# Decoder layer: hierarchical gated attention, cross-attention and top-two expert feed-forward

A Trainium2 kernel in raw Bass, and a series of changes to it. Each change is traced through the code, then its result is given.

The kernel takes the batch in `NG` groups of four sequences, and each engine runs its own queue: group 0, a loop over `i` from 1 to `NG - 1`, and a closing section (the sync engine has opening loads in place of group 0 and unrolls its last pass). Pass `i` computes the `H` attention heads of group `i` and, in `pre` and one `tail_piece` per head, the output projection, cross-attention and expert feed-forward of the group before. The tensor engine's tail products alternate between the PSUM banks `tail0` and `tail1`: `tail_mm` counts fills, `tail_free` counts drains, and `fills(i, f)` gives how many fills of that bank precede fill `f`. The scalar and vector engines drain the banks, gpsimd computes reciprocal roots, and the sync engine issues the loads and stores. All order between engines comes from explicit semaphore waits, so every wait needs its increment to come from work that is not queued behind that wait.

## The inputs

The reference program's inputs, by name, type and shape:

~~~text
x: float32 [16, 128, 256]
ctx_1024: float32 [16, 128, 256]
L0_attn_Wq: float32 [256, 1024]
L0_attn_Wk: float32 [256, 1024]
L0_attn_Wv: float32 [256, 1024]
L0_attn_Wg: float32 [256, 1024]
L0_attn_Wo: float32 [1024, 256]
L0_xattn_W: float32 [256, 256]
L0_ffn_gate_w: float32 [8, 256]
L0_ffn_down_w: float32 [8, 64, 256]
L0_ffn_down_b: float32 [8, 64]
L0_ffn_up_w: float32 [8, 256, 64]
L0_ffn_up_b: float32 [8, 256]
~~~

## The kernel

This version passes the check below.

~~~python
from contextlib import ExitStack
import numpy as np
import concourse.bass as bass
from concourse import mybir
P = 128
F32 = mybir.dt.float32
I32 = mybir.dt.int32
U32 = mybir.dt.uint32
ALU = mybir.AluOpType
ACT = mybir.ActivationFunctionType
AX = mybir.AxisListType.X
LN_EPS = 1e-5
NORM_EPS = 1e-12
TOPW_EPS = 1e-8
LEVELS = 7
BLOCK = 32
OUTER = LEVELS - 1
INNER = 5
def shape_constants(sequences):
    ident = np.eye(P, dtype=np.float32)
    s = np.arange(P)[:, None] % BLOCK
    t = np.arange(BLOCK)[None, :]
    owned = [s == t] + [((s >> (l + 1)) == (t >> (l + 1))) & ((s >> l) % 2 == 0) & ((t >> l) % 2 == 1)
                        for l in range(INNER)]
    owned = np.stack([np.tile(m, (1, sequences)) for m in owned], axis=1).astype(np.float32)
    experts = np.broadcast_to(np.arange(8, dtype=np.float32), (P, 8)).copy()
    return ident, owned, experts
def decoder_kernel(nc, x, ctx, ctxT, wq, wk, wv, wg, wo, xwT, gateT, downT, down_b, up, up_b,
                   ident_c, owned_c, experts_c, out):
    B, T, D = x.shape
    H = wq.shape[1] // P
    KC = D // P
    GB = 4
    NG = B // GB
    N = GB * T
    E = gateT.shape[1]
    EJ = downT.shape[1] // P
    assert T == P and D == 256 and N == 512 and E == 8
    with ExitStack() as stack:
        def sb(name, shape, dt=F32):
            return stack.enter_context(nc.sbuf_tensor(name, shape, dt))
        def bank(name):
            return stack.enter_context(nc.psum_tensor(name, [P, 512], F32))
        def sem(name):
            return stack.enter_context(nc.semaphore(name))
        wq_sb, wk_sb, wv_sb, wg_sb = (sb(n, [P, KC, H * P]) for n in ("wq_sb", "wk_sb", "wv_sb", "wg_sb"))
        wo_sb = sb("wo_sb", [P, H, D])
        xw_sb = sb("xw_sb", [P, KC, D])
        gate_sb = sb("gate_sb", [P, KC, E])
        down_sb = sb("down_sb", [P, KC, EJ * P])
        downb_sb = sb("downb_sb", [P, EJ])
        up_sb = sb("up_sb", [P, EJ, D])
        upb_sb = sb("upb_sb", [E, D])
        ident = sb("ident", [P, P])
        N_IN = GB * BLOCK
        owned = sb("owned", [P, 1 + INNER, N_IN])
        experts = sb("experts", [P, E])
        ones = sb("ones", [P, 2])
        scratch = sb("scratch", [P, 1])
        pool_scratch = sb("pool_scratch", [P, 1])
        neg_half = sb("neg_half", [P, 8])
        x_next = sb("x_next", [P, GB, D])
        x_res = sb("x_res", [P, GB, D])
        ctx_sb = sb("ctx_sb", [P, GB, D])
        ctxT_sb = sb("ctxT_sb", [P, KC, GB, T])
        stats = sb("stats", [P, GB, 6])
        mean_var = sb("mean_var", [P, GB, 2])
        var_eps = sb("var_eps", [P, GB])
        rstd = sb("rstd", [P, GB])
        xn = sb("xn", [P, GB, D])
        xnT = sb("xnT", [P, KC, N])
        alpha = sb("alpha", [P, 2, N])
        q_raw = sb("q_raw", [P, 2, N])
        qk_dec = sb("qk_dec", [P, 2, 2, N])
        squares = sb("squares", [P, 2, N])
        spans = sb("spans", [P, N])
        norm_sq = sb("norm_sq", [P, 2, GB])
        rnorm = sb("rnorm", [P, 2, 2, GB])
        v_sb = sb("v_sb", [P, 2, GB, P])
        by_level = sb("by_level", [P, 1 + INNER, GB, BLOCK])
        blocks = sb("blocks", [P, GB, BLOCK])
        attnT = sb("attnT", [P, GB, T])
        o_sb = sb("o_sb", [P, GB, P])
        oT_sb = sb("oT_sb", [P, H, N])
        x_mid = sb("x_mid", [P, GB, D])
        xnT2 = sb("xnT2", [P, KC, N])
        projT = sb("projT", [P, KC, GB, T])
        neg_max = sb("neg_max", [P, GB])
        probs = sb("probs", [P, GB, T])
        prob_sum = sb("prob_sum", [P, GB])
        prob_rsum = sb("prob_rsum", [P, GB])
        probsT = sb("probsT", [P, GB, T])
        pooled = sb("pooled", [P, KC * GB])
        logits = sb("logits", [P, GB, E])
        gate_max = sb("gate_max", [P, GB])
        gate_exp = sb("gate_exp", [P, GB, E])
        gate_sum = sb("gate_sum", [P, GB])
        top_val = sb("top_val", [P, GB, 8])
        top_idx = sb("top_idx", [P, GB, 8], U32)
        top_num = sb("top_num", [P, GB, 8])
        is_first = sb("is_first", [P, GB, E])
        is_second = sb("is_second", [P, GB, E])
        top_sum = sb("top_sum", [P, GB])
        weight = sb("weight", [P, GB, E])
        weight_col = sb("weight_col", [P, EJ, GB])
        weightT = sb("weightT", [E, GB, T])
        hidden = sb("hidden", [P, EJ, N])
        out_sb = sb("out_sb", [P, GB, D])
        bank_q, bank_k, bank_gv, bank_lo, bank_hi, bank_o, tail0, tail1 = (
            bank(n) for n in ("bank_q", "bank_k", "bank_gv", "bank_lo", "bank_hi", "bank_o", "tail0", "tail1"))
        tails = (tail0, tail1)
        w_in, c_in, x_in, ctx_in, out_done = (sem(n) for n in ("w_in", "c_in", "x_in", "ctx_in", "out_done"))
        consts_set = sem("consts_set")
        g_mm, q_mm, k_mm, v_mm, norm_mm, level_mm, o_mm, oT_mm = (
            sem(n) for n in ("g_mm", "q_mm", "k_mm", "v_mm", "norm_mm", "level_mm", "o_mm", "oT_mm"))
        tail_mm = (sem("tail_mm0"), sem("tail_mm1"))
        tail_free = (sem("tail_free0"), sem("tail_free1"))
        alpha_set, q_set, k_set, oT_set, attnT_set = (
            sem(n) for n in ("alpha_set", "q_set", "k_set", "oT_set", "attnT_set"))
        gate_exp_set = sem("gate_exp_set")
        level0_set, decayed, span_set, masked, blocks_set, norm_sq_set, v_set, o_set = (
            sem(n) for n in ("level0_set", "decayed", "span_set", "masked", "blocks_set", "norm_sq_set", "v_set", "o_set"))
        ln_stat, ln_var, ln_out = sem("ln_stat"), sem("ln_var"), sem("ln_out")
        ln_rstd, rnorm_set, x_res_set = sem("ln_rstd"), sem("rnorm_set"), sem("x_res_set")
        row_stat, max_set, pooled_set, gate_max_set, logits_set, small, weighted = (
            sem(n) for n in ("row_stat", "max_set", "pooled_set", "gate_max_set", "logits_set", "small", "weighted"))
        (WO0, WO1, PROJ0, PROJ1, XT0, XT1, X2T0, X2T1, SCORES, PT, AV0, AV1, X3T0, X3T1,
         GATE, H0, H1, H2, H3, WT, UP0, UP1) = range(22)
        def fills(i, f):
            if isinstance(i, int) and i == 0:
                return 0
            return 11 * i - 10 + f // 2 - (1 if isinstance(i, int) and i == NG and f > XT1 else 0)
        def norms_done(i, k):
            if isinstance(i, int) and i == 0:
                return 0
            return 3 * i - 2 + k - (1 if isinstance(i, int) and i == NG else 0)
        def positive(engine, s, value):
            if not isinstance(value, int) or value > 0:
                engine.wait_ge(s, value)
        def view(tensor, start, dims):
            whole = tensor[:]
            return bass.AP(whole.tensor, whole.offset + start, [list(whole.ap[0])] + dims)
        N_W, N_C = 16 * 11, 16 * 3
        block = stack.enter_context(nc.Block())
        @block.sync
        def _(sp):
            def load_x(i):
                sp.dma_start(x_next[:], x[bass.ts(i, GB)].rearrange("b t d -> t b d")).then_inc(x_in, 16)
            def load_ctx(i):
                for c in range(KC):
                    sp.dma_start(ctxT_sb[:, c], ctxT[bass.ts(i, GB), P * c:P * c + P].rearrange("b p t -> p b t")
                                 ).then_inc(ctx_in, 16)
            def load_ctx2(i):
                sp.dma_start(ctx_sb[:], ctx[bass.ts(i, GB)].rearrange("b t d -> t b d")).then_inc(ctx_in, 16)
            load_x(0)
            for dst, src in ((ident, ident_c), (owned, owned_c), (experts, experts_c)):
                sp.dma_start(dst[:], src).then_inc(c_in, 16)
            for dst, src in ((wg_sb, wg), (wq_sb, wq), (wk_sb, wk), (wv_sb, wv)):
                sp.dma_start(dst[:], src.rearrange("(c p) n -> p c n", p=P)).then_inc(w_in, 16)
            load_ctx(0)
            load_ctx2(0)
            sp.dma_start(wo_sb[:], wo.rearrange("(h p) n -> p h n", p=P)).then_inc(w_in, 16)
            for dst, src in ((xw_sb, xwT), (gate_sb, gateT), (down_sb, downT)):
                sp.dma_start(dst[:], src.rearrange("(c p) n -> p c n", p=P)).then_inc(w_in, 16)
            sp.dma_start(downb_sb[:], down_b).then_inc(w_in, 16)
            sp.dma_start(up_sb[:], up.rearrange("(j p) n -> p j n", p=P)).then_inc(w_in, 16)
            sp.dma_start(upb_sb[:], up_b).then_inc(w_in, 16)
            sp.wait_ge(ln_out, 1)
            sp.wait_ge(x_res_set, 1)
            load_x(1)
            def store(i):
                for f in (UP0, UP1):
                    sp.wait_ge(tail_free[f % 2], fills(i, f) + 1)
                sp.dma_start(out[bass.ts(i - 1, GB)].rearrange("b t d -> t b d"), out_sb[:]).then_inc(out_done, 16)
            def body(i, last):
                sp.wait_ge(tail_mm[1], fills(i, PROJ1) + 1)
                load_ctx(i)
                if not last:
                    sp.wait_ge(x_res_set, i + 1)
                    sp.wait_ge(ln_out, norms_done(i, 0) + 1)
                    load_x(i + 1)
                sp.wait_ge(tail_mm[1], fills(i, AV1) + 1)
                load_ctx2(i)
                store(i)
            with sp.Fori(1, NG - 1) as i:
                body(i, False)
            body(NG - 1, True)
            store(NG)
            sp.wait_ge(out_done, 16 * NG)
        @block.gpsimd
        def _(pool):
            nc.gpsimd.memset(neg_half[:], -0.5)
            nc.gpsimd.memset(ones[:], 1.0)
            nc.gpsimd.memset(attnT[:], 0.0).then_inc(consts_set, 1)
            pool.wait_ge(consts_set, 1)
            def ln_power(i, k):
                pool.wait_ge(ln_var, norms_done(i, k) + 1)
                positive(pool, ln_out, norms_done(i, k))
                nc.gpsimd.tensor_tensor(rstd[:], var_eps[:], neg_half[:, 0:GB], ALU.pow).then_inc(ln_rstd, 1)
            def keep_x(i):
                pool.wait_ge(x_in, 16 * (i + 1))
                if not (isinstance(i, int) and i == 0):
                    for f in (WO0, WO1):
                        pool.wait_ge(tail_free[f], fills(i, f) + 1)
                nc.gpsimd.tensor_tensor(pool_scratch[:], neg_half[:, 0:1], neg_half[:, 0:1], ALU.mult)
                nc.gpsimd.tensor_copy(x_res[:], x_next[:]).then_inc(x_res_set, 1)
            def reciprocal_norms(n, par):
                pool.wait_ge(norm_sq_set, n + 1)
                if not (isinstance(n, int) and n < 2):
                    pool.wait_ge(v_set, n - 1)
                    pool.wait_ge(o_set, n - 1)
                nc.gpsimd.tensor_tensor(rnorm[:, par].rearrange("p a b -> p (a b)"),
                                        norm_sq[:].rearrange("p a b -> p (a b)"), neg_half[:],
                                        ALU.pow).then_inc(rnorm_set, 1)
            def body(i, tail):
                ln_power(i, 0)
                keep_x(i)
                if tail:
                    ln_power(i, 1)
                reciprocal_norms(i * H, 0)
                for h in range(H):
                    if tail and h == 4:
                        ln_power(i, 2)
                    if h < H - 1:
                        reciprocal_norms(i * H + h + 1, (h + 1) % 2)
            body(0, False)
            with pool.Fori(1, NG) as i:
                body(i, True)
            ln_power(NG, 1)
            ln_power(NG, 2)
        @block.scalar
        def _(act):
            def head_in(n, par):
                act.wait_ge(g_mm, n + 1)
                if not (isinstance(n, int) and n < 2):
                    act.wait_ge(level_mm, LEVELS * (n - 1))
                nc.scalar.activation(alpha[:, par], bank_gv[:], ACT.Sigmoid).then_inc(alpha_set, 1)
                act.wait_ge(q_mm, n + 1)
                positive(act, norm_mm, n)
                nc.scalar.copy(q_raw[:, par], bank_q[:])
                nc.scalar.activation(squares[:, 0], bank_q[:], ACT.Square).then_inc(q_set, 1)
                act.wait_ge(k_mm, n + 1)
                nc.scalar.copy(qk_dec[:, par, 1], bank_k[:])
                nc.scalar.activation(squares[:, 1], bank_k[:], ACT.Square).then_inc(k_set, 1)
            def oT_out(n, h):
                act.wait_ge(oT_mm, n + 1)
                nc.scalar.copy(oT_sb[:, h], bank_o[:]).then_inc(oT_set, 1)
            def expand(n):
                positive(act, o_mm, n)
                act.wait_ge(level_mm, LEVELS * (n + 1))
                outer = bank_o[:].rearrange("p (b t) -> p b t", b=GB)
                for r in range(3):
                    lo, t0 = BLOCK * r, BLOCK * (r + 1) if r != 1 else 2 * BLOCK
                    nc.scalar.copy(attnT[lo:lo + BLOCK, :, t0:T], outer[lo:lo + BLOCK, :, t0:T])
                act.wait_ge(blocks_set, n + 1)
                for r in range(T // BLOCK):
                    lo = BLOCK * r
                    last = nc.scalar.copy(attnT[lo:lo + BLOCK, :, lo:lo + BLOCK], blocks[lo:lo + BLOCK])
                last.then_inc(attnT_set, 1)
            def pre(i, heads, tail):
                if tail:
                    for f in (PROJ0, PROJ1):
                        act.wait_ge(tail_mm[f % 2], fills(i, f) + 1)
                        nc.scalar.copy(projT[:, f % 2].rearrange("p b t -> p (b t)"),
                                       tails[f % 2][:]).then_inc(tail_free[f % 2], 1)
                if heads:
                    for f in (XT0, XT1):
                        act.wait_ge(tail_mm[f % 2], fills(i, f) + 1)
                        nc.scalar.copy(xnT[:, f % 2], tails[f % 2][:]).then_inc(tail_free[f % 2], 1)
            def gelu(i, f):
                j = f - H0
                act.wait_ge(tail_mm[f % 2], fills(i, f) + 1)
                nc.scalar.activation(hidden[:, j], tails[f % 2][:], ACT.Gelu,
                                     bias=downb_sb[:, j:j + 1]).then_inc(tail_free[f % 2], 1)
            def tail_piece(i, s):
                if s == 1 or s == 5:
                    for f in (X2T0, X2T1) if s == 1 else (X3T0, X3T1):
                        act.wait_ge(tail_mm[f % 2], fills(i, f) + 1)
                        nc.scalar.copy(xnT2[:, f % 2], tails[f % 2][:]).then_inc(tail_free[f % 2], 1)
                if s == 2:
                    act.wait_ge(max_set, i)
                    for b in range(GB):
                        last = nc.scalar.activation(probs[:, b], tail0[:, T * b:T * b + T], ACT.Exp,
                                                    bias=neg_max[:, b:b + 1], accum_out=prob_sum[:, b:b + 1])
                    last.then_inc(tail_free[0], 1)
                if s == 3:
                    act.wait_ge(tail_mm[1], fills(i, PT) + 1)
                    nc.scalar.copy(probsT[:].rearrange("p b t -> p (b t)"), tail1[:]).then_inc(tail_free[1], 1)
                if s == 6:
                    act.wait_ge(logits_set, i)
                    nc.scalar.activation(gate_exp[:], logits[:], ACT.Exp).then_inc(gate_exp_set, 1)
                    gelu(i, H0)
                if s == 7:
                    gelu(i, H3)
            def late_piece(i, s):
                if s == 6:
                    gelu(i, H1)
                    gelu(i, H2)
            def body(i, tail):
                pre(i, True, tail)
                head_in(i * H, 0)
                for h in range(H):
                    n = i * H + h
                    if h < H - 1:
                        head_in(n + 1, (h + 1) % 2)
                    if h > 0:
                        oT_out(n - 1, h - 1)
                    if tail:
                        tail_piece(i, h)
                    expand(n)
                    if tail:
                        late_piece(i, h)
                oT_out(i * H + H - 1, H - 1)
            act.wait_ge(consts_set, 1)
            body(0, False)
            act.wait_ge(w_in, N_W)
            with act.Fori(1, NG) as i:
                body(i, True)
            pre(NG, False, True)
            for s in range(H):
                tail_piece(NG, s)
                late_piece(NG, s)
        @block.vector
        def _(dve):
            def wait_first(s, value):
                dve.wait_ge(s, value)
                nc.vector.memset(scratch[:], 0.0)
            def layernorm(i, k, src):
                base = norms_done(i, k)
                for b in range(GB):
                    last = nc.vector.bn_stats(stats[:, b], src[:, b])
                last.then_inc(ln_stat, 1)
                wait_first(ln_stat, 2 * base + 1)
                for b in range(GB):
                    last = nc.vector.bn_aggr(mean_var[:, b], stats[:, b])
                last.then_inc(ln_stat, 1)
                dve.wait_ge(ln_stat, 2 * base + 2)
                nc.vector.tensor_scalar(var_eps[:], mean_var[:, :, 1], LN_EPS, None, ALU.add).then_inc(ln_var, 1)
                dve.wait_ge(ln_rstd, base + 1)
                if k == 1 and not (isinstance(i, int) and i == NG):
                    dve.wait_ge(tail_mm[1], fills(i, XT1) + 1)
                elif k == 2:
                    dve.wait_ge(tail_mm[1], fills(i, X2T1) + 1)
                for b in range(GB):
                    last = nc.vector.tensor_scalar(xn[:, b], src[:, b], mean_var[:, b, 0:1], rstd[:, b:b + 1],
                                                   ALU.subtract, ALU.mult)
                last.then_inc(ln_out, 1)
            def q_decayed(n, par):
                dve.wait_ge(q_set, n + 1)
                dve.wait_ge(alpha_set, n + 1)
                if not (isinstance(n, int) and n < 2):
                    dve.wait_ge(level_mm, LEVELS * (n - 1))
                nc.vector.tensor_tensor(qk_dec[:, par, 0], q_raw[:, par], alpha[:, par], ALU.mult).then_inc(level0_set, 1)
            def decay(n, par, l):
                w = 2 ** (l - 1)
                m = N // (2 * w)
                src = spans if l > 1 else alpha
                off = (0 if l > 1 else par * N) + (0 if l < 3 else 2 * (N // 2 - N // 2 ** (l - 1)))
                pair = view(qk_dec, par * 2 * N + w, [[N - w, 2], [2 * w, m], [1, w]])
                other = view(src, off, [[1, 2], [2, m], [0, w]])
                dve.wait_ge(level_mm, LEVELS * n + l)
                dve.wait_ge(k_set, n + 1) if l == 1 else dve.wait_ge(span_set, 5 * n + l - 1)
                dve.wait_ge(level0_set, n + 1) if l == 1 else dve.wait_ge(decayed, OUTER * n + l - 1)
                nc.vector.tensor_tensor(pair, pair, other, ALU.mult).then_inc(decayed, 1)
                if l < LEVELS - 1:
                    to = 2 * (N // 2 - N // 2 ** l)
                    nc.vector.tensor_tensor(spans[:, to:to + m], view(src, off, [[2, m]]),
                                            view(src, off + 1, [[2, m]]), ALU.mult).then_inc(span_set, 1)
            def mask(n, half):
                slots = slice(0, 4) if half == 0 else slice(4, 6)
                of_bank = (bank_lo, bank_hi)[half][:, 0:(4 if half == 0 else 2) * N_IN]
                dve.wait_ge(level_mm, LEVELS * n + (3 if half == 0 else 5))
                nc.vector.tensor_tensor(by_level[:, slots].rearrange("p l b t -> p l (b t)"),
                                        of_bank.rearrange("p (l m) -> p l m", m=N_IN),
                                        owned[:, slots], ALU.mult).then_inc(masked, 1)
                if half == 1:
                    dve.wait_ge(masked, 2 * n + 2)
                    positive(dve, attnT_set, n)
                    nc.vector.tensor_reduce(blocks[:].rearrange("p b t -> p (b t)"),
                                            by_level[:].rearrange("p l b t -> p (b t) l"), AX,
                                            ALU.add).then_inc(blocks_set, 1)
            def squares_in(n):
                dve.wait_ge(norm_mm, n + 1)
                positive(dve, rnorm_set, n)
                nc.vector.tensor_scalar(norm_sq[:].rearrange("p a b -> p (a b)"), bank_k[:, 0:2 * GB],
                                        NORM_EPS * NORM_EPS, None, ALU.max).then_inc(norm_sq_set, 1)
            def v_scaled(n, par):
                dve.wait_ge(v_mm, n + 1)
                dve.wait_ge(rnorm_set, n + 1)
                if not (isinstance(n, int) and n < 2):
                    dve.wait_ge(o_mm, n - 1)
                nc.vector.tensor_tensor(v_sb[:, par], bank_gv[:].rearrange("p (b v) -> p b v", b=GB),
                                        rnorm[:, par, 1].unsqueeze(2).broadcast_to([P, GB, P]),
                                        ALU.mult).then_inc(v_set, 1)
            def o_scaled(n, par):
                dve.wait_ge(o_mm, n + 1)
                positive(dve, oT_mm, n)
                nc.vector.tensor_tensor(o_sb[:], bank_o[:].rearrange("p (b v) -> p b v", b=GB),
                                        rnorm[:, par, 0].unsqueeze(2).broadcast_to([P, GB, P]),
                                        ALU.mult).then_inc(o_set, 1)
            SMALL = 11
            def softmaxed_gate(i):
                base = SMALL * (i - 1)
                count = [0]
                def link(ins, plain=False):
                    ins.then_inc(small, 1)
                    count[0] += 1
                    (wait_first if plain else dve.wait_ge)(small, base + count[0])
                def wide(a):
                    return a.unsqueeze(2).broadcast_to([P, GB, E])
                dve.wait_ge(gate_exp_set, i)
                link(nc.vector.tensor_reduce(gate_sum[:], gate_exp[:], AX, ALU.add))
                link(nc.vector.reciprocal(gate_sum[:], gate_sum[:]))
                link(nc.vector.tensor_tensor(gate_exp[:], gate_exp[:], wide(gate_sum[:]), ALU.mult), True)
                for b in range(GB):
                    ins = nc.vector.max(top_val[:, b], gate_exp[:, b])
                link(ins, True)
                for b in range(GB):
                    ins = nc.vector.max_index(top_idx[:, b], top_val[:, b], gate_exp[:, b])
                link(ins)
                link(nc.vector.tensor_copy(top_num[:], top_idx[:]))
                every = experts[:].unsqueeze(1).broadcast_to([P, GB, E])
                nc.vector.tensor_tensor(is_first[:], every, top_num[:, :, 0:1].broadcast_to([P, GB, E]), ALU.is_equal)
                nc.vector.tensor_tensor(is_second[:], every, top_num[:, :, 1:2].broadcast_to([P, GB, E]), ALU.is_equal)
                link(nc.vector.tensor_tensor(top_sum[:], top_val[:, :, 0], top_val[:, :, 1], ALU.add))
                nc.vector.tensor_scalar(top_sum[:], top_sum[:], TOPW_EPS, None, ALU.add)
                link(nc.vector.tensor_tensor(is_first[:], is_first[:], is_second[:], ALU.add))
                nc.vector.reciprocal(top_sum[:], top_sum[:])
                link(nc.vector.tensor_tensor(weight[:], gate_exp[:], is_first[:], ALU.mult))
                link(nc.vector.tensor_tensor(weight[:], weight[:], wide(top_sum[:]), ALU.mult))
                pairs = weight[:].rearrange("p b (j e) -> p j b e", e=2)
                nc.vector.tensor_copy(weight_col[0:64], pairs[0:64, :, :, 0])
                link(nc.vector.tensor_copy(weight_col[64:P], pairs[64:P, :, :, 1]))
                assert count[0] == SMALL
            def tail_piece(i, s):
                if s == 0:
                    dve.wait_ge(x_res_set, i)
                    for f in (WO0, WO1):
                        dve.wait_ge(tail_mm[f], fills(i, f) + 1)
                        nc.vector.tensor_tensor(x_mid[:, 2 * f:2 * f + 2],
                                                tails[f][:].rearrange("p (b d) -> p b d", b=2),
                                                x_res[:, 2 * f:2 * f + 2], ALU.add).then_inc(tail_free[f], 1)
                    for f in (WO0, WO1):
                        dve.wait_ge(tail_free[f], fills(i, f) + 1)
                    layernorm(i, 1, x_mid)
                if s == 2:
                    dve.wait_ge(tail_mm[0], fills(i, SCORES) + 1)
                    nc.vector.tensor_reduce(prob_rsum[:], tail0[:].rearrange("p (b t) -> p b t", b=GB), AX,
                                            ALU.max).then_inc(row_stat, 1)
                    dve.wait_ge(row_stat, 2 * (i - 1) + 1)
                    nc.vector.tensor_scalar(neg_max[:], prob_rsum[:], -1.0, None, ALU.mult).then_inc(max_set, 1)
                if s == 4:
                    dve.wait_ge(tail_free[0], fills(i, SCORES) + 1)
                    nc.vector.reciprocal(prob_rsum[:], prob_sum[:]).then_inc(row_stat, 1)
                    dve.wait_ge(row_stat, 2 * (i - 1) + 2)
                    for f in (AV0, AV1):
                        dve.wait_ge(tail_mm[f % 2], fills(i, f) + 1)
                        for m in range(2):
                            b = 2 * (f - AV0) + m
                            ins = nc.vector.scalar_tensor_tensor(
                                out=x_mid[:, b], in0=tails[f % 2][:, D * m:D * m + D], scalar=prob_rsum[:, b:b + 1],
                                in1=x_mid[:, b], op0=ALU.mult, op1=ALU.add)
                        ins.then_inc(tail_free[f % 2], 1)
                    for f in (AV0, AV1):
                        dve.wait_ge(tail_free[f % 2], fills(i, f) + 1)
                    layernorm(i, 2, x_mid)
                if s == 5:
                    dve.wait_ge(tail_free[1], fills(i, X3T1) + 1)
                    nc.vector.tensor_reduce(pooled[:], xnT2[:].rearrange("p c (b t) -> p (c b) t", b=GB), AX,
                                            ALU.add).then_inc(pooled_set, 1)
                if s == 6:
                    dve.wait_ge(tail_mm[0], fills(i, GATE) + 1)
                    nc.vector.tensor_scalar(logits[:].rearrange("p b e -> p (b e)"), tail0[:, 0:GB * E], 1.0 / T, None,
                                            ALU.mult).then_inc(tail_free[0], 1)
                    dve.wait_ge(tail_free[0], fills(i, GATE) + 1)
                    nc.vector.tensor_reduce(gate_max[:], logits[:], AX, ALU.max).then_inc(gate_max_set, 1)
                    dve.wait_ge(gate_max_set, i)
                    nc.vector.tensor_tensor(logits[:], logits[:], gate_max[:].unsqueeze(2).broadcast_to([P, GB, E]),
                                            ALU.subtract).then_inc(logits_set, 1)
                if s == 7:
                    for j in range(EJ):
                        f = H0 + j
                        dve.wait_ge(tail_free[f % 2], fills(i, f) + 1)
                        ins = nc.vector.tensor_tensor(
                            hidden[:, j].rearrange("p (b t) -> p b t", b=GB),
                            hidden[:, j].rearrange("p (b t) -> p b t", b=GB),
                            weight_col[:, j].unsqueeze(2).broadcast_to([P, GB, T]), ALU.mult)
                    ins.then_inc(weighted, 1)
            def late_piece(i, s):
                if s == 6:
                    softmaxed_gate(i)
                if s == 7:
                    dve.wait_ge(tail_mm[1], fills(i, WT) + 1)
                    nc.vector.tensor_copy(weightT[:].rearrange("e b t -> e (b t)"), tail1[0:E, :]).then_inc(tail_free[1], 1)
                    if not (isinstance(i, int) and i == 1):
                        dve.wait_ge(out_done, 16 * (i - 1))
                    for f in (UP0, UP1):
                        k = f - UP0
                        dve.wait_ge(tail_mm[k], fills(i, f) + 1)
                        nc.vector.tensor_tensor(out_sb[:, 2 * k:2 * k + 2],
                                                tails[k][:].rearrange("p (b d) -> p b d", b=2),
                                                x_mid[:, 2 * k:2 * k + 2], ALU.add).then_inc(tail_free[k], 1)
            def head_start(n, par):
                squares_in(n)
                v_scaled(n, par)
            def body(i, tail):
                dve.wait_ge(x_in, 16 * (i + 1))
                layernorm(i, 0, x_next)
                if tail:
                    tail_piece(i, 0)
                q_decayed(i * H, 0)
                head_start(i * H, 0)
                for h in range(H):
                    n, par = i * H + h, h % 2
                    decay(n, par, 1)
                    decay(n, par, 2)
                    if h > 0:
                        o_scaled(n - 1, 1 - par)
                    if tail and h > 0:
                        tail_piece(i, h)
                    decay(n, par, 3)
                    if h < H - 1:
                        q_decayed(n + 1, 1 - par)
                    decay(n, par, 4)
                    mask(n, 0)
                    decay(n, par, 5)
                    decay(n, par, 6)
                    mask(n, 1)
                    if h < H - 1:
                        head_start(n + 1, 1 - par)
                    if tail:
                        late_piece(i, h)
                o_scaled(i * H + H - 1, (H - 1) % 2)
            dve.wait_ge(c_in, N_C)
            body(0, False)
            with dve.Fori(1, NG) as i:
                body(i, True)
            for s in range(H):
                tail_piece(NG, s)
                late_piece(NG, s)
        @block.tensor
        def _(pe):
            mm = nc.tensor.matmul
            def project(w, dst, h):
                for c in range(KC):
                    last = mm(dst[:], w[:, c, P * h:P * h + P], xnT[:, c], start=(c == 0), stop=(c == KC - 1))
                return last
            def project_g(n, h):
                positive(pe, v_set, n)
                project(wg_sb, bank_gv, h).then_inc(g_mm, 1)
            def project_q(n, h):
                positive(pe, q_set, n)
                project(wq_sb, bank_q, h).then_inc(q_mm, 1)
            def project_k(n, h):
                positive(pe, norm_sq_set, n)
                project(wk_sb, bank_k, h).then_inc(k_mm, 1)
            def project_v(n, h):
                pe.wait_ge(alpha_set, n + 1)
                for b in range(GB):
                    for c in range(KC):
                        last = mm(bank_gv[:, P * b:P * b + P], xnT[:, c, T * b:T * b + T], wv_sb[:, c, P * h:P * h + P],
                                  start=(c == 0), stop=(c == KC - 1))
                last.then_inc(v_mm, 1)
            def norms(n):
                pe.wait_ge(q_set, n + 1)
                pe.wait_ge(k_set, n + 1)
                for a in range(2):
                    for b in range(GB):
                        last = mm(bank_k[:, GB * a + b:GB * a + b + 1], squares[:, a, T * b:T * b + T], ones[:, 0:1],
                                  start=True, stop=True)
                last.then_inc(norm_mm, 1)
            def block_products(dst, slot, left, right):
                for b in range(GB):
                    for r in range(T // BLOCK):
                        at = T * b + BLOCK * r
                        to = slot * GB * BLOCK + b * BLOCK
                        last = mm(dst[BLOCK * r:BLOCK * r + BLOCK, to:to + BLOCK], left[:, at:at + BLOCK],
                                  right[:, at:at + BLOCK], start=True, stop=True)
                return last
            def level(n, par, l):
                q, k = qk_dec[:, par, 0], qk_dec[:, par, 1]
                if l > 0:
                    pe.wait_ge(decayed, OUTER * n + l)
                if l == 0:
                    pe.wait_ge(level0_set, n + 1)
                    pe.wait_ge(k_set, n + 1)
                    pe.wait_ge(q_set, n + 1)
                    positive(pe, masked, 2 * n)
                    block_products(bank_lo, 0, k, q_raw[:, par])
                    last = block_products(bank_lo, 1, k, q)
                elif l < 3:
                    last = block_products(bank_lo, l + 1, k, q)
                elif l < INNER:
                    last = block_products(bank_hi, l - 3, k, q)
                else:
                    if l == INNER:
                        positive(pe, oT_set, n)
                    w = 2 ** l
                    for b in range(GB):
                        for s in range(0, T, 2 * w):
                            at = T * b + s
                            last = mm(bank_o[s:s + w, at + w:at + 2 * w], k[:, at:at + w], q[:, at + w:at + 2 * w],
                                      start=True, stop=True)
                last.then_inc(level_mm, 1)
            def attend(n, par):
                pe.wait_ge(attnT_set, n + 1)
                pe.wait_ge(v_set, n + 1)
                for b in range(GB):
                    last = mm(bank_o[:, P * b:P * b + P], attnT[:, b], v_sb[:, par, b], start=True, stop=True)
                last.then_inc(o_mm, 1)
            def attend_transposed(n):
                pe.wait_ge(o_set, n + 1)
                for b in range(GB):
                    last = nc.tensor.transpose(bank_o[:, P * b:P * b + P], o_sb[:, b], ident[:])
                last.then_inc(oT_mm, 1)
            def fill(i, f):
                positive(pe, tail_free[f % 2], fills(i, f))
                return tails[f % 2]
            def transposed(i, f0):
                for c in range(KC):
                    dst = fill(i, f0 + c)
                    for b in range(GB):
                        last = nc.tensor.transpose(dst[:, T * b:T * b + T], xn[:, b, P * c:P * c + P], ident[:])
                    last.then_inc(tail_mm[(f0 + c) % 2], 1)
            def pre(i, heads, tail):
                if tail:
                    pe.wait_ge(ctx_in, 16 * (KC + 1) * i)
                    pe.wait_ge(oT_set, H * i)
                    for f in (WO0, WO1):
                        dst = fill(i, f)
                        for m in range(2):
                            b = 2 * f + m
                            for h in range(H):
                                last = mm(dst[:, D * m:D * m + D], oT_sb[:, h, T * b:T * b + T], wo_sb[:, h],
                                          start=(h == 0), stop=(h == H - 1))
                        last.then_inc(tail_mm[f], 1)
                    for f in (PROJ0, PROJ1):
                        j = f - PROJ0
                        dst = fill(i, f)
                        for c in range(KC):
                            last = mm(dst[:], xw_sb[:, c, P * j:P * j + P], ctxT_sb[:, c].rearrange("p b t -> p (b t)"),
                                      start=(c == 0), stop=(c == KC - 1))
                        last.then_inc(tail_mm[j], 1)
                if heads:
                    pe.wait_ge(ln_out, norms_done(i, 0) + 1)
                    transposed(i, XT0)
                    pe.wait_ge(tail_free[1], fills(i, XT1) + 1)
                    pe.wait_ge(tail_free[0], fills(i, XT0) + 1)
            def tail_piece(i, s):
                if s == 0:
                    pe.wait_ge(ln_out, norms_done(i, 1) + 1)
                    transposed(i, X2T0)
                if s == 1:
                    pe.wait_ge(tail_free[0], fills(i, X2T0) + 1)
                    pe.wait_ge(tail_free[1], fills(i, X2T1) + 1)
                    dst = fill(i, SCORES)
                    for b in range(GB):
                        for c in range(KC):
                            last = mm(dst[:, T * b:T * b + T], xnT2[:, c, T * b:T * b + T], projT[:, c, b],
                                      start=(c == 0), stop=(c == KC - 1))
                    last.then_inc(tail_mm[0], 1)
                if s == 2:
                    pe.wait_ge(tail_free[0], fills(i, SCORES) + 1)
                    dst = fill(i, PT)
                    for b in range(GB):
                        last = nc.tensor.transpose(dst[:, T * b:T * b + T], probs[:, b], ident[:])
                    last.then_inc(tail_mm[1], 1)
                if s == 3:
                    pe.wait_ge(tail_free[1], fills(i, PT) + 1)
                    for f in (AV0, AV1):
                        dst = fill(i, f)
                        for m in range(2):
                            b = 2 * (f - AV0) + m
                            last = mm(dst[:, D * m:D * m + D], probsT[:, b], ctx_sb[:, b], start=True, stop=True)
                        last.then_inc(tail_mm[f % 2], 1)
                if s == 4:
                    pe.wait_ge(ln_out, norms_done(i, 2) + 1)
                    transposed(i, X3T0)
                if s == 5:
                    pe.wait_ge(pooled_set, i)
                    dst = fill(i, GATE)
                    for b in range(GB):
                        for c in range(KC):
                            last = mm(dst[:, E * b:E * b + E],
                                      pooled[:, GB * c + b:GB * c + b + 1].broadcast_to([P, P]), gate_sb[:, c],
                                      start=(c == 0), stop=(c == KC - 1))
                    last.then_inc(tail_mm[0], 1)
                if s == 5 or s == 6:
                    for f in (H0,) if s == 5 else (H1, H2, H3):
                        j = f - H0
                        dst = fill(i, f)
                        for c in range(KC):
                            last = mm(dst[:], down_sb[:, c, P * j:P * j + P], xnT2[:, c], start=(c == 0),
                                      stop=(c == KC - 1))
                        last.then_inc(tail_mm[f % 2], 1)
                if s == 7:
                    pe.wait_ge(small, 11 * i)
                    dst = fill(i, WT)
                    for b in range(GB):
                        last = nc.tensor.transpose(dst[0:E, T * b:T * b + T], weight[:, b], ident[:])
                    last.then_inc(tail_mm[1], 1)
                    pe.wait_ge(weighted, i)
                    pe.wait_ge(tail_free[1], fills(i, WT) + 1)
                    for f in (UP0, UP1):
                        dst = fill(i, f)
                        for m in range(2):
                            b = 2 * (f - UP0) + m
                            for j in range(EJ):
                                mm(dst[:, D * m:D * m + D], hidden[:, j, T * b:T * b + T], up_sb[:, j],
                                   start=(j == 0), stop=False)
                            last = mm(dst[:, D * m:D * m + D], weightT[:, b], upb_sb[:], start=False, stop=True)
                        last.then_inc(tail_mm[f % 2], 1)
            def body(i, tail):
                pre(i, True, tail)
                n = i * H
                project_g(n, 0)
                project_q(n, 0)
                project_k(n, 0)
                project_v(n, 0)
                norms(n)
                for h in range(H):
                    n, par, more = i * H + h, h % 2, h < H - 1
                    if more:
                        project_g(n + 1, h + 1)
                    level(n, par, 0)
                    if more:
                        project_q(n + 1, h + 1)
                    level(n, par, 1)
                    if h > 0:
                        attend(n - 1, 1 - par)
                    if more:
                        project_k(n + 1, h + 1)
                    level(n, par, 2)
                    if h > 0:
                        attend_transposed(n - 1)
                    level(n, par, 3)
                    if more:
                        project_v(n + 1, h + 1)
                    level(n, par, 4)
                    if more:
                        norms(n + 1)
                    level(n, par, 5)
                    level(n, par, 6)
                    if tail:
                        tail_piece(i, h)
                attend(n, par)
                attend_transposed(n)
            pe.wait_ge(c_in, N_C)
            pe.wait_ge(consts_set, 1)
            pe.wait_ge(w_in, N_W)
            body(0, False)
            with pe.Fori(1, NG) as i:
                body(i, True)
            pre(NG, False, True)
            for s in range(H):
                tail_piece(NG, s)
def kernel(x, ctx_1024, L0_attn_Wq, L0_attn_Wk, L0_attn_Wv, L0_attn_Wg, L0_attn_Wo, L0_xattn_W,
           L0_ffn_gate_w, L0_ffn_down_w, L0_ffn_down_b, L0_ffn_up_w, L0_ffn_up_b):
    import concourse.bacc as bacc
    from concourse.bass_utils import run_bass_kernel_spmd
    E, BN, D = L0_ffn_down_w.shape
    ident, owned, experts = shape_constants(4)
    arrays = {
        "x": x,
        "ctx": ctx_1024,
        "ctxT": np.transpose(ctx_1024, (0, 2, 1)),
        "wq": L0_attn_Wq, "wk": L0_attn_Wk, "wv": L0_attn_Wv, "wg": L0_attn_Wg, "wo": L0_attn_Wo,
        "xwT": np.transpose(L0_xattn_W),
        "gateT": np.transpose(L0_ffn_gate_w),
        "downT": np.transpose(np.reshape(L0_ffn_down_w, (E * BN, D))),
        "down_b": np.transpose(np.reshape(L0_ffn_down_b, (E * BN // P, P))),
        "up": np.reshape(np.transpose(L0_ffn_up_w, (0, 2, 1)), (E * BN, D)),
        "up_b": L0_ffn_up_b,
        "ident_c": ident, "owned_c": owned, "experts_c": experts,
    }
    arrays = {name + "_dram": np.ascontiguousarray(a) for name, a in arrays.items()}
    nc = bacc.Bacc("TRN2", target_bir_lowering=False, num_devices=1)
    args = [nc.dram_tensor(name, a.shape, mybir.dt.from_np(a.dtype), kind="ExternalInput").ap()
            for name, a in arrays.items()]
    out = nc.dram_tensor("out_dram", x.shape, F32, kind="ExternalOutput").ap()
    decoder_kernel(nc, *args, out)
    r = run_bass_kernel_spmd(nc, [arrays], core_ids=[0])
    return r.results[0]["out_dram"]
~~~

## The check

Each version is built for the chip and then run in the instruction-level simulator with its race detector on. The run must end, and the outputs must be finite and agree with the reference within bounds. A version can fail by a data race (a PSUM bank conflict among them), a semaphore race, a deadlock, NaN or inf, wrong values, a read of memory that it has not written, or a refusal by the build. The simulator fills memory that was never written with NaN and refuses most reads of bytes that still belong to an earlier tile.

## Change 1, to the kernel above

~~~diff
--- before.py
+++ after.py
@@ -319,7 +319,6 @@
             pre(NG, False, True)
             for s in range(H):
                 tail_piece(NG, s)
-                late_piece(NG, s)
         @block.vector
         def _(dve):
             def wait_first(s, value):
~~~

The scalar engine's closing loop over `s`, which finishes the last group after `pre(NG, False, True)`, no longer calls `late_piece(NG, s)`. Two things are to be checked: whether `hidden[:, 1]` and `hidden[:, 2]` hold the last group's values when the vector engine scales them, and whether every fill of `tail0` and `tail1` in that group still gets the `tail_free` increment that later waits count.

Apart from the vector engine's scaling in place, `hidden[:, 1]` and `hidden[:, 2]` are written only by `gelu(i, H1)` and `gelu(i, H2)`, and `late_piece` holds the only calls of these. `body` still makes them in passes 1 to `NG - 1`; in the closing pass `NG` nothing does, so both slices keep the previous group's values. The vector engine does not get to use them: in `tail_piece(NG, 7)` it waits for `tail_free[0]` at `fills(NG, H1) + 1` before it scales slice 1.

`fills(NG, H1)` is 11 * NG - 10 + 8 - 1 = 11 * NG - 3. The GATE drain brings `tail_free[0]` to that count, so H1 is filled and `tail_mm[0]` stands at 11 * NG - 2. H2 takes `tail1` after `gelu(NG, H0)`. H3 needs `tail0` again, and `fill` waits for `tail_free[0]` at 11 * NG - 2; the missing increment is H1's.

The scalar engine goes from `gelu(NG, H0)` to `gelu(NG, H3)`, which waits for `tail_mm[0]` at 11 * NG - 1. Only the H3 products raise it so far. The tensor engine waits for a drain of `tail0`, and the scalar engine waits for the next fill of it.

Verdict: it deadlocks.

Result: the version deadlocked.

~~~text
DeadlockException: Deadlock detected!
simulate(): machine quiescent with 18 timeline(s) still parked — deadlock:
  Core 0: PE waits for ACT, ACT waits for PE.
  The program has branches, so an instruction said to be still to come may never run.
  Core 0: PE is stuck at I-5249 (Matmult, kernel.py:692): tail_free0 (Sem116) is 41 and must be >= 42. ACT I-751 (Activation, kernel.py:273) would add 1, but ACT is stuck at it; 1 more instruction would add to it.
  Core 0: ACT is stuck at I-751 (Activation, kernel.py:273): tail_mm0 (Sem114) is 42 and must be >= 43. PE I-5250 (Matmult, kernel.py:692) would add 1, but comes 1 instruction after I-5249, where PE is stuck; 1 more instruction would add to 
~~~

## Change 2, to the kernel above

~~~diff
--- before.py
+++ after.py
@@ -289,13 +289,12 @@
                 if s == 6:
                     act.wait_ge(logits_set, i)
                     nc.scalar.activation(gate_exp[:], logits[:], ACT.Exp).then_inc(gate_exp_set, 1)
-                    gelu(i, H0)
-                if s == 7:
-                    gelu(i, H3)
-            def late_piece(i, s):
-                if s == 6:
-                    gelu(i, H1)
-                    gelu(i, H2)
+                if s == 6 or s == 7:
+                    for f in (H0, H1) if s == 6 else (H2, H3):
+                        j = f - H0
+                        act.wait_ge(tail_mm[f % 2], fills(i, f) + 1)
+                        nc.scalar.activation(hidden[:, j], tails[f % 2][:], ACT.Gelu,
+                                             bias=downb_sb[:, j:j + 1]).then_inc(tail_free[f % 2], 1)
             def body(i, tail):
                 pre(i, True, tail)
                 head_in(i * H, 0)
@@ -308,8 +307,6 @@
                     if tail:
                         tail_piece(i, h)
                     expand(n)
-                    if tail:
-                        late_piece(i, h)
                 oT_out(i * H + H - 1, H - 1)
             act.wait_ge(consts_set, 1)
             body(0, False)
@@ -319,7 +316,6 @@
             pre(NG, False, True)
             for s in range(H):
                 tail_piece(NG, s)
-                late_piece(NG, s)
         @block.vector
         def _(dve):
             def wait_first(s, value):
~~~

The scalar engine now applies Gelu to H0 and H1 in `tail_piece` at `s == 6` and to H2 and H3 at `s == 7`, and its `late_piece` is removed. Two things are to be checked: whether the H1 fill awaited before `expand(n)` depends on nothing that this `expand(n)` produces, and whether `tail_free` for H2 and H3 arrives without waiting on work queued behind it.

Let n be the head of `h == 6`. Before the H1 products the tensor engine runs `attend(n - 1, 1 - par)`, the levels of n and the projections of n + 1. From the scalar engine these need `attnT_set` at n, raised by `expand(n - 1)`, `oT_set` at n, and `alpha_set`, `q_set` and `k_set` at n + 2, all queued before this piece. The H1 fill needs the vector engine's GATE drain, and the decays and `mask(n, 1)` need `attnT_set` only at n. What `expand(n)` raises is first awaited by the next head's `attend`. So H1 arrives.

Draining H0 and H1 frees `tail1` for H2 and `tail0` for H3, and the tensor engine issues both in the same `tail_piece(i, 6)`. Before `s == 7` the scalar engine has only `expand(n)`, whose levels and blocks do not wait for these drains, and `oT_out` for head n. The latter needs level 2 of head n + 1 and `o_set` at n + 1. The vector engine supplies both, through `decay` and `o_scaled`, before its `tail_piece(i, 7)` waits for the four drains. The tensor engine's `fill(i, WT)` comes later still. The closing loop keeps this order with no heads between, so every drain arrives.

Verdict: it passes the check.

Result: the version passed the check.

## Change 3, to the kernel above

~~~diff
--- before.py
+++ after.py
@@ -308,8 +308,6 @@
                     if tail:
                         tail_piece(i, h)
                     expand(n)
-                    if tail:
-                        late_piece(i, h)
                 oT_out(i * H + H - 1, H - 1)
             act.wait_ge(consts_set, 1)
             body(0, False)
@@ -319,7 +317,6 @@
             pre(NG, False, True)
             for s in range(H):
                 tail_piece(NG, s)
-                late_piece(NG, s)
         @block.vector
         def _(dve):
             def wait_first(s, value):
~~~

Both calls of the scalar engine's `late_piece` are removed, one in `body` and one in the closing loop, while its definition stays. Two things are to be checked: whether the H1 and H2 fills are still drained with the `tail_free` increments that `fill` waits for, and whether `hidden[:, 1]` and `hidden[:, 2]` are written for each group before the vector engine scales them.

`late_piece` contains the only calls `gelu(i, H1)` and `gelu(i, H2)`. In pass 1, the first with a tail, `fills(1, H1)` is 11 - 10 + 8 = 9, and the GATE drain brings `tail_free[0]` to 9, so H1 fills `tail0`. H2 fills `tail1` after `gelu(1, H0)`. H3 then asks `fill` for `tail_free[0]` at `fills(1, H3)` = 10. Nothing drains H1, so the count stays at 9 and the tensor engine stops inside `tail_piece(1, 6)`.

Let n be the head of `h == 6`. The scalar engine finishes `expand(n)` and enters `oT_out` for n, which waits for `oT_mm` at n + 1. `attend_transposed(n)` belongs to the tensor engine's next head, behind the stopped fill. The scalar engine's next increment of `tail_free[0]`, in `gelu(1, H3)`, lies behind that `oT_out` and itself waits for the H3 fill. The circle is closed.

`hidden[:, 1]` and `hidden[:, 2]` have no other writer but the vector engine's scaling in place, so they receive no group's values. That second fault is not met: the vector engine stops in `decay` for head n + 1, whose level 0 is never issued, before it reaches the scaling.

Verdict: it deadlocks.

Result: the version deadlocked.

~~~text
DeadlockException: Deadlock detected!
simulate(): machine quiescent with 15 timeline(s) still parked — deadlock:
  Core 0: PE waits for ACT, ACT waits for PE.
  The program has branches, so an instruction said to be still to come may never run.
  Core 0: PE is stuck at I-4944 (Matmult, kernel.py:690): tail_free0 (Sem116) is 9 and must be >= 10. ACT I-465 (TensorCopy, kernel.py:264) adds 1 on each pass of its loop, and ACT is stuck in that loop at I-702; 18 more instructions would add to it.
  Core 0: ACT is stuck at I-702 (TensorCopy, kernel.py:247): oT_mm (Sem113) is 14 and must be >= 15. PE I-3916 (Matmult, kernel.py:611) adds 1 on each pass of its loop, and PE is stuck in that loop at I-4944; 7 more instructions would add to it.
[cut]
~~~
